# A change to a kernel

A Trainium2 kernel in Tile. Each change is traced through the code before it is run; then its result is given, and at the end why.

## The inputs

From the reference program:

~~~python
kernel_name = 'mk_adj_resnorm_d2_adj_256_42c066'
~~~

The reference program's inputs, by name, type and shape:

~~~text
x: float32 [16, 1024, 256]
adj: float32 [16, 1024, 1024]
L0_gnn_W: float32 [256, 256]
L0_gnn_a1: float32 [256]
L0_gnn_a2: float32 [256]
L0_gnn_g1: float32 [1024]
L0_gnn_b1: float32 [1024]
L0_gnn_g2: float32 [1024]
L0_gnn_b2: float32 [1024]
L0_gnn_g3: float32 [256]
L0_gnn_b3: float32 [256]
L1_gnn_W: float32 [4, 256, 256]
L1_gnn_w1: float32 [4, 256]
L1_gnn_b1: float32 [4]
L1_gnn_w2: float32 [4, 256]
L1_gnn_b2: float32 [4]
L1_gnn_alpha: float32 [4]
L1_gnn_bias: float32 [4, 256]
~~~

## The kernel

This version passes the check below. Parts that the changes do not touch are left out, as marked.

~~~python
from contextlib import ExitStack
import concourse.bass as bass
import concourse.tile as tile
from concourse import mybir
from concourse.masks import make_identity
from concourse._compat import with_exitstack
F32 = mybir.dt.float32
BF16 = mybir.dt.bfloat16
F32R = mybir.dt.float32r
FP16 = mybir.dt.float16
I32 = mybir.dt.int32
U32 = mybir.dt.uint32
AF = mybir.ActivationFunctionType
ALU = mybir.AluOpType
AX = mybir.AxisListType
PSUM = bass.MemoryType.PSUM
P = 128
EPS = 1e-5
SLOPE = 0.2
E1 = 1.718281828459045
# ... lines 21 to 44 left out
):
    nc = tc.nc
    B, N, F = x.shape
    H = W.shape[0]
    K = N // P
    C = F // P
    HALF = 512
    NH = N // HALF
    KH = HALF // P
    cpool = ctx.enter_context(tc.tile_pool(name="cpool", bufs=1))
    dpool = ctx.enter_context(tc.tile_pool(name="dpool", bufs=1, space=bass.MemoryType.DRAM))
    ident = cpool.tile([P, P], F32, name="ident")
# ... lines 57 to 59 left out
    vecs = cpool.tile([P, P], F32, name="vecs")
    s3 = cpool.tile([P, C], F32, name="s3")
    t3 = cpool.tile([P, C], F32, name="t3")
    h_dram = [dpool.tile([P, C, N], F32, name=f"h_dram_{b}") for b in range(B)]
    wh_dram = [dpool.tile([P, K, F], F32, name=f"wh_dram_{b}") for b in range(B)]
# ... lines 65 to 71 stand in the diff
        def __init__(self):
            self.b = 0
            self.mark = cpool.tile([1, 1], F32, name="mark")
# ... lines 75 to 85 left out
    casts = Casts()
    F1, F2 = F + 1, F + 2
# ... lines 88 to 95 stand in the diff
    ones16 = cpool.tile([P, P], BF16, name="ones16")
    nc.vector.memset(ones16, 1.0)
    tri16 = cpool.tile([P, P], BF16, name="tri16")
# ... lines 99 to 109 left out
    with tc.tile_pool(name="ipool", bufs=1) as ipool:
# ... lines 111 to 121 left out
    W1s = cpool.tile([P, C, H, F], F32, name="W1s")
    bias1 = cpool.tile([P, H, F], F32, name="bias1")
    fb_bc = cpool.tile([P, 2 * H], F32, name="fb_bc")
    al_bc = cpool.tile([P, H], F32, name="al_bc")
# ... lines 126 to 132 stand in the diff
    nc.scalar.copy(ones_r, ones)
    def vectors1(wp, wps):
        for fc in range(C):
            nc.sync.dma_start(
                W1s[:, fc], W[:, fc * P : (fc + 1) * P, :].rearrange("h p o -> p h o")
# ... lines 138 to 152 left out
        mc = wp.tile([P, 2 * H], F32, name="mc")
        nc.vector.tensor_scalar(mc, pc, 1.0 / F, None, ALU.mult)
# ... lines 155 to 160 stand in the diff
        nc.sync.dma_start(fb_bc[:, 0:H], lb1.partition_broadcast(P))
        nc.sync.dma_start(fb_bc[:, H : 2 * H], lb2.partition_broadcast(P))
        nc.sync.dma_start(al_bc, alpha.partition_broadcast(P))
        nc.vector.tensor_scalar(om_bc, al_bc, -1.0, 1.0, ALU.mult, ALU.add)
        nc.vector.memset(neg1, -1.0)
    with ExitStack() as l0:
        mpool = l0.enter_context(tc.tile_pool(name="mpool", bufs=2))
        spool = l0.enter_context(tc.tile_pool(name="spool", bufs=1))
        qpool = l0.enter_context(tc.tile_pool(name="qpool", bufs=1))
# ... lines 170 to 177 left out
        F2 = F + 2
        FX = F2 + 2 * H
        with tc.tile_pool(name="apool", bufs=1) as apool, tc.tile_pool(
            name="aps", bufs=2, space=PSUM
        ) as aps, tc.tile_pool(name="aps_w", bufs=4, space=PSUM) as aps_w:
# ... lines 183 to 187 left out
            rows = apool.tile([P, P], F32, name="rows")
# ... lines 189 to 228 left out
            KK = 2
            for b in range(B):
                wx = apool.tile([P, K, FX], F32, tag="wx", name=f"wx_{b}", bufs=3)
                for kk in range(K // KK):
                    px = aps.tile([P, KK, C, P], F32, tag="px", name=f"px0_{b}_{kk}")
# ... lines 234 to 242 left out
                    for k in range(KK):
# ... lines 244 to 247 left out
                                start=(fc == 0), stop=(fc == C - 1),
                            )
# ... lines 250 to 256 stand in the diff
                    load_x(b + 6)
                if b == 1:
# ... lines 259 to 270 left out
        with tc.tile_pool(name="bpool", bufs=1) as bpool, tc.tile_pool(
            name="bps", bufs=2, space=PSUM
        ) as bps, tc.tile_pool(name="bps_t", bufs=2, space=PSUM) as bps_t:
# ... lines 274 to 446 left out
        with tc.tile_pool(name="wk", bufs=1) as wk, tc.tile_pool(
            name="ps_a", bufs=4, space=PSUM
        ) as ps_a, tc.tile_pool(name="ps_s", bufs=2, space=PSUM) as ps_s:
            mn3 = wk.tile([P, B * NH, C], F32, name="mn3")
# ... lines 451 to 470 left out
            def divisors(b):
# ... lines 472 to 479 left out
                rd[b] = wk.tile([P, N], F32, tag="rd", name=f"rd_{b}", bufs=2)
# ... lines 481 to 489 left out
            acc = {}
            def aggregate(b, hf, k):
                for oc in range(C):
                    if k == 0:
                        acc[b, hf, oc] = ps_a.tile([P, HALF], F32, tag="a", name=f"pa_{b}_{hf}_{oc}")
                    nc.tensor.matmul(
                        acc[b, hf, oc],
                        wh[b][:, k, oc * P : (oc + 1) * P],
                        ems[b, k][:, hf * HALF : (hf + 1) * HALF],
                        start=(k == 0),
                        stop=(k == K - 1),
                    )
            def store(b, hf):
# ... lines 503 to 520 stand in the diff
                    nc.sync.dma_start(h_dram[b], hb[b])
            for k in range(K):
# ... lines 523 to 525 left out
            for b in range(B):
                for n in range(NH * K):
# ... lines 528 to 538 left out
                        store(b, 0)
                    if n % 2 == 0 and b + 1 < B:
# ... lines 541 to 546 stand in the diff
                    load(b + 2)
            store(B - 1, NH - 1)
            mv3 = wk.tile([P, C, 2], F32, name="mv3")
            var3 = wk.tile([P, C], F32, name="var3")
            nc.vector.tensor_reduce(mv3[:, :, 0], mn3.rearrange("p n c -> p c n"), AX.X, ALU.add)
# ... lines 552 to 563 left out
    def dense(arm):
        for fc in range(C):
            nc.sync.dma_start(
                W1s[:, fc], W[:, fc * P : (fc + 1) * P, :].rearrange("h p o -> p h o")
            )
        mpool = arm.enter_context(tc.tile_pool(name="mpool", bufs=2))
        xpool = arm.enter_context(tc.tile_pool(name="xpool", bufs=2))
        h2pool = arm.enter_context(tc.tile_pool(name="h2pool", bufs=1))
# ... lines 572 to 580 stand in the diff
        ps_v = arm.enter_context(tc.tile_pool(name="ps_v", bufs=1, space=PSUM))
        ps_f = arm.enter_context(tc.tile_pool(name="ps_f", bufs=1, space=PSUM))
        ps_s = arm.enter_context(tc.tile_pool(name="ps_s", bufs=2, space=PSUM))
        class Graph:
            def __init__(self, b):
                self.b = b
                self.A, self.g, self.w = {}, {}, {}
# ... lines 588 to 598 stand in the diff
                )
                nc.vector.tensor_scalar(
                    hv, hv, s3[:, oc : oc + 1], t31[:, oc : oc + 1], ALU.mult, ALU.add
                )
                nc.vector.scalar_tensor_tensor(hv, m, 1.0, hv, ALU.min, ALU.max)
            def share(self, k):
                if k == 0:
                    self.pf = ps_f.tile([P, K, 2 * H], F32, tag="f", name=f"pf_{self.b}")
# ... lines 607 to 630 left out
            def scale(self, k):
                xk = self.x[:, k, :]
                nc.vector.tensor_scalar(
                    xk, xk, self.rs[:, 1, k : k + 1], self.rs[:, 2, k : k + 1], ALU.mult, ALU.add
                )
# ... lines 636 to 642 stand in the diff
                nc.vector.tensor_tensor(
# ... lines 644 to 646 left out
                f2 = self.f[:, :, H : 2 * H]
# ... lines 648 to 661 left out
            def total(self):
                b = self.b
                t = pk.tile([P, 4, F], F32, tag="hm", name=f"t_{b}", bufs=1)
# ... lines 665 to 667 left out
                px = ps_s.tile([P, F], F32, tag="s", name=f"pX_{b}")
                nc.tensor.matmul(px, ones, t[:, 0], start=True, stop=True)
                self.X = pk.tile([P, F], F32, tag="X", name=f"X_{b}", bufs=2)
# ... lines 671 to 717 left out
                ar = pk.tile([H * K, P], F32, tag="ar", name=f"ar_{self.b}", bufs=2)
# ... lines 719 to 721 left out
                self.A[h] = pk.tile([P, N], F32, tag="A", name=f"A_{self.b}_{h}", bufs=3)
# ... lines 723 to 763 left out
                self.sT = pk.tile([P, C, P], F32, tag="sT", name=f"sT_{self.nm}", bufs=3)
# ... lines 765 to 782 left out
                g.acc[pair] = pk.tile([P, 2, F], F32, tag="acc", name=f"acc_{nm}", bufs=5)
# ... lines 784 to 849 left out
        last, pv, ready = None, None, None
        for u, (g, h, hf) in enumerate(units):
# ... lines 852 to 886 left out
    with ExitStack() as l1:
        xpool = l1.enter_context(tc.tile_pool(name="x1pool", bufs=3))
        hpool = l1.enter_context(tc.tile_pool(name="hpool", bufs=1))
        pk = l1.enter_context(tc.tile_pool(name="pk", bufs=1))
        ps_u = l1.enter_context(tc.tile_pool(name="ps_u", bufs=3, space=PSUM))
        ps_t = l1.enter_context(tc.tile_pool(name="ps_t", bufs=1, space=PSUM))
        ps_v = l1.enter_context(tc.tile_pool(name="ps_v", bufs=2, space=PSUM))
        ps_s = l1.enter_context(tc.tile_pool(name="ps_s", bufs=2, space=PSUM))
        TW = P + 2 * H
        IW = pk.tile([P, C, TW], F32, name="IW")
        for oc in range(C):
            nc.vector.tensor_copy(IW[:, oc, 0:P], ident)
        nc.vector.tensor_copy(IW[:, :, P:TW], WW)
        QR = (H + 1) * QB
# ... lines 901 to 916 left out
        nc.vector.memset(bits[:, QB - 1 : QB], -float(1 << (QB - 1)))
        every = pk.tile([P, 1], I32, name="every")
        nc.vector.memset(every, (1 << QB) - 1)
# ... lines 920 to 935 stand in the diff
        add16 = pk.tile([P, K, NB + 1], BF16, name="add16")
        nc.vector.tensor_copy(add16, add)
        cols = pk.tile([P, K, NQ], FP16, name="cols")
        jj = pk.tile([P, K, NQ], I32, tag="pi", name="jj", bufs=1)
# ... lines 940 to 946 left out
        nc.vector.tensor_reduce(in16, ident.rearrange("p (r q) -> p r q", q=8), AX.X, ALU.add)
        in16h = pk.tile([P, 16], FP16, name="in16h")
# ... lines 949 to 959 stand in the diff
        nc.vector.memset(act, 0.0)
        lanes = pk.tile([P, 16, 8], FP16, name="lanes")
        for i in range(16):
            nc.vector.memset(lanes[:, i], float(i))
        wl = pk.tile([P, H, F], F32, tag="rw", name="wl", bufs=2)
# ... lines 965 to 980 stand in the diff
        class Lists:
            def __init__(self, b):
                self.b, self.rw = b, {}
# ... lines 984 to 990 stand in the diff
                for k in range(K):
                    for q in range(KH):
                        nc.tensor.matmul(
                            self.pc[:, k, q, :], self.rw[hf][:, q, k * P : (k + 1) * P],
                            add16[:, hf * KH + q, :], start=True, stop=True,
# ... lines 996 to 1003 stand in the diff
                    self.wd[:, :, hf * n : (hf + 1) * n].rearrange("p k (q n) -> p k q n", q=KH),
                    self.pc[:, :, :, 0:NB],
                )
                nc.vector.tensor_reduce(self.wl[:, hf], self.pc[:, :, :, NB], AX.X, ALU.add)
# ... lines 1008 to 1023 left out
            def placed(self):
# ... lines 1025 to 1029 left out
                self.hi = pk.tile([P, K, NQ], FP16, tag="hi", name=f"hi_{b}", bufs=1)
                nc.vector.tensor_tensor(self.hi, pp[:, 0:K, :], pi, ALU.subtract)
                nc.vector.tensor_copy(low[:, :, 0:NQ], pi)
            def low(self, part):
# ... lines 1034 to 1037 left out
                    self.B[hf] = pk.tile([P, KH * 6, 16, 8], FP16, tag="rw", name=f"B_{self.b}_{hf}", bufs=2)
                k0 = 2 * (part % 2)
                nc.vector.tensor_tensor(
                    self.B[hf][:, 6 * k0 : 6 * k0 + 12],
                    low[:, 2 * part : 2 * part + 2].rearrange("p k (g q) -> p (k g) q", q=8)
                    .unsqueeze(2).to_broadcast([P, 12, 16, 8]),
                    lanes.unsqueeze(1).to_broadcast([P, 12, 16, 8]), ALU.is_equal,
# ... lines 1045 to 1132 stand in the diff
            for i, (q, level) in enumerate(places):
                OF[q].append((name, i))
        class Chunk:
# ... lines 1136 to 1149 stand in the diff
                    out=self.xc[:, i, :], out_offset=None, in_=xe_dram[g.b % 2],
                    in_offset=bass.IndirectOffsetOnAxis(ap=g.l.ix[:, c : c + 1], axis=0),
                )
            def weigh(self):
                n, xc, g = self.n, self.xc, self.g
                q0, q1 = self.places[0][0], self.places[-1][0]
# ... lines 1156 to 1158 left out
                wi = flat.bitcast(I32)[:, a : a + (n - 1) * step + 1 : step]
                mi = pk.tile([P, n, QB], I32, tag="mi" + self.big, name=f"mi_{self.nm}", bufs=2)
                nc.vector.tensor_tensor(
                    mi, wi.unsqueeze(2).to_broadcast([P, n, QB]),
# ... lines 1163 to 1191 stand in the diff
                )
        class Graph:
            def __init__(self, b):
# ... lines 1195 to 1197 left out
                self.c = {name: Chunk(self, name) for name in CHUNKS}
            def load_h(self):
                b = self.b
                self.h = hpool.tile([P, C, N], F32, tag="h", name=f"h_{b}")
# ... lines 1202 to 1213 stand in the diff
            def exps(self, oc, hf):
                hv = self.h[:, oc, hf * HALF : (hf + 1) * HALF]
                self.m = pk.tile([P, HALF], F32, tag="hm", name=f"hm_{self.b}_{oc}_{hf}", bufs=2)
# ... lines 1217 to 1222 left out
            def elu(self, oc, hf):
                hv = self.h[:, oc, hf * HALF : (hf + 1) * HALF]
# ... lines 1225 to 1232 left out
            def residual(self, k):
                if k == 0:
                    self.fs = pk.tile([P, K, C, 2 * H], F32, tag="fs", name=f"fs_{self.b}", bufs=2)
                    self.mv = pk.tile([P, 2, K], F32, tag="mv", name=f"mv_{self.b}", bufs=2)
                xk = self.x[:, k, 0:F]
                nc.vector.tensor_tensor_reduce(
                    out=xk, in0=self.pz[k][:, :, 0:P], in1=xk.rearrange("p (c f) -> p c f", c=C),
                    scale=1.0, scalar=0.0,
# ... lines 1241 to 1264 left out
            def scale(self, k):
                xk = self.x[:, k, 0:F]
                nc.scalar.activation(
                    xk, xk, AF.Identity, bias=self.rs[:, 2, k : k + 1], scale=self.rs[:, 1, k : k + 1]
                )
# ... lines 1270 to 1276 stand in the diff
                )
                nc.vector.tensor_tensor(
                    self.f, self.f, fb_bc.unsqueeze(1).to_broadcast([P, K, 2 * H]), ALU.add
# ... lines 1280 to 1293 stand in the diff
                k = 4 * part
                nc.vector.tensor_tensor(
                    self.xs[:, 2 * part : 2 * part + 2], self.x[:, k : k + 2], self.x[:, k + 2 : k + 4], ALU.add
                )
            def total(self):
                px = self.px = ps_s.tile([1, F], F32, tag="s", name=f"pX_{self.b}")
# ... lines 1300 to 1318 stand in the diff
                    nc.tensor.matmul(
                        pu[0:QR, 0:F], c.w[:, k].rearrange("p h q -> p (h q)"), c.xc[:, k, 0:F],
                        start=(i == 0), stop=(i == len(OF[q]) - 1),
                    )
            def gather_last(self):
                self.pu = ps_s.tile([P, F], F32, tag="s", name=f"pul_{self.b}")
# ... lines 1325 to 1331 stand in the diff
                self.pt = ps_s.tile([P, C, H, QB], F32, tag="s", name=f"ptl_{self.b}")
                for fc in range(C):
                    nc.tensor.matmul(
                        self.pt[:, fc].rearrange("p h q -> p (h q)"),
# ... lines 1336 to 1338 left out
            def turned_last(self):
                self.sl = pk.tile([P, C, H, QB], F32, tag="sTl", name=f"sTl_{self.b}", bufs=2)
                nc.scalar.copy(self.sl, self.pt)
        HP = 2
        class Unit:
# ... lines 1344 to 1348 left out
            def gather(self, n):
                f, new = self.first, {(0, 0): (0, 1), (0, 1): (2,), (1, 1): (3, 4)}.get((self.hp, n), ())
                if (self.hp, n) == (0, 0):
                    f.pu = {}
                if new:
# ... lines 1354 to 1360 stand in the diff
                if self.hp == 0:
                    f.z = pk.tile([P, NB], F32, tag="z", name=f"z_{self.nm}", bufs=3)
                for i, n in ((0, 2), (2, 1)) if self.hp == 0 else ((3, 2),):
                    nc.vector.reciprocal(f.z[0:QR, i : i + n], f.pu[i, "sums"][0:QR, 0:n])
# ... lines 1365 to 1370 left out
            def turn(self):
                self.pt = ps_t.tile([P, NB, H, QB], F32, tag="t", name=f"pt_{self.nm}")
                for i in range(NB):
                    nc.tensor.matmul(
                        self.pt[:, i].rearrange("p h q -> p (h q)"),
                        self.first.s[0:QR, i, self.hp * P : (self.hp + 1) * P],
                        MX[0:QR].rearrange("p h q -> p (h q)"), start=True, stop=True,
                    )
            def turned(self):
                f, u = self.first, self.it
# ... lines 1381 to 1390 stand in the diff
                    for fc in range(C):
                        nc.tensor.matmul(
                            self.pv[:, hh, :], self.first.sT[:, fc, self.hp * HP + hh, :],
                            W1s[:, fc, self.hp * HP + hh, :],
# ... lines 1395 to 1404 left out
            def sum(self):
                g, it, nm, v = self.g, self.it, self.nm, self.v2
                if self.hp == 0:
                    g.acc = pk.tile([P, HP, F], F32, tag="acc", name=f"acc_{nm}", bufs=2)
# ... lines 1409 to 1414 left out
                self.mv = pk.tile([P, 2], F32, tag="omv", name=f"omv_{nm}", bufs=5)
# ... lines 1416 to 1443 left out
            def close(self):
                if self.hp == 1:
                    nc.scalar.activation(
                        self.o, self.o, AF.Identity, bias=self.rs[:, 2:3], scale=self.rs[:, 1:2]
# ... lines 1448 to 1454 stand in the diff
            'lh': -29, ('rw', 0): -29, ('rw', 1): -28, ('words', 0): -27, ('words', 1):
            -22, 'used': -20, 'places': -20, 'low': (-18, -18, -17, -16), 'high': (-19,
            -15), 'higher': -14, 'pick': -14, 'order': -11, 'lx': -23, 'spans': -12,
            'norm': -11, 'scale': (-11, -11), 'table': -9, 'spread': -10, 'total': -9,
# ... lines 1459 to 1474 stand in the diff
            def each(f, *n):
                return lambda: f(*n)
            def turned(n, f, then, *args):
                first[n] += [each(f, *args)]
# ... lines 1479 to 1510 left out
            for part in range(2):
                early[AT["scale"][part] + 1] += [each(g.halve, part)]
            turned(AT["total"], g.total, g.totalled)
            after[AT["total"] + 1] += [g.store_total]
# ... lines 1515 to 1522 stand in the diff
            return early, first, after, late
        graphs = [Graph(b) for b in range(B)]
# ... lines 1525 to 1603 left out
~~~

## The check

Each version is built for the chip and then run in the instruction-level simulator with its race detector on. The run must end, and the outputs must be finite and agree with the reference within bounds. A version can fail by a data race, a semaphore race, a deadlock, NaN or inf, wrong values, a read of memory that it has not written, or a refusal by the build. The simulator fills memory that was never written with NaN and refuses most reads of bytes that still belong to an earlier tile. Tile gives a tile its slot at its first write; tiles of one tag take their slots in the order in which the code first writes them, while other ready work may be reordered; a deadlock over slots is found when the kernel is built.

## Change 1, to the kernel above

~~~diff
--- before.py
+++ after.py
@@ -65,7 +65,7 @@
     th_dram = dpool.tile([B, N], F32, name="th_dram")
     ec_dram = dpool.tile([B, N], F32, name="ec_dram")
     u_dram = [dpool.tile([N // P, H, 125], F32, name=f"u_dram_{b}") for b in range(B)]
-    v_dram = [dpool.tile([N // P, H, 3], F32, name=f"v_dram_{b}") for b in range(B)]
+    v_dram = [dpool.tile([H, N // P, 3], F32, name=f"v_dram_{b}") for b in range(B)]
     a_dram = [dpool.tile([H, N], F32, name=f"a_dram_{b}") for b in range(B)]
     adj16 = [dpool.tile([N, N], BF16, name=f"adj16_{b}") for b in range(B)]
     class Casts:
@@ -88,8 +88,9 @@
     assert K == 8 and H == 4
     QB, NB = 25, 5
     NQ = K * NB + 1
-    LEVELS = [4] + [2] * 6 + [1] * (NQ - 7)
-    WB = F + 2 * H
+    LEVELS = [1] * (NQ - 1) + [3]
+    LO = 2
+    WB = F1 + 2 * H
     XW = WB + NQ
     FAINT = 1.0e-20
     xe_dram = [dpool.tile([N + 2, XW], F32, name=f"xe_dram_{i}") for i in range(2)]
@@ -126,7 +127,7 @@
     om_bc = cpool.tile([P, H], F32, name="om_bc")
     neg1 = cpool.tile([P, 1], F32, name="neg1")
     WW = cpool.tile([P, C, 2 * H], F32, name="WW")
-    xw = cpool.tile([P, B, K, 2 * H], F32, name="xw")
+    xw_dram = [dpool.tile([N, 2 * H], F32, name=f"xw_dram_{b}") for b in range(B)]
     ones = cpool.tile([P, P], F32, name="ones")
     nc.vector.memset(ones, 1.0)
     ones_r = cpool.tile([P, P], F32R, name="ones_r")
@@ -155,6 +156,9 @@
         nc.vector.tensor_tensor(
             WW, WW, mc.unsqueeze(1).to_broadcast([P, C, 2 * H]), ALU.subtract
         )
+    def shifted1():
+        nc.sync.dma_start(W1s[1:P, 0], W[:, 0 : P - 1, :].rearrange("h p o -> p h o"))
+        nc.sync.dma_start(W1s[:, 1], W[:, P - 1 : F - 1, :].rearrange("h p o -> p h o"))
     def parameters1():
         nc.sync.dma_start(bias1, bias.partition_broadcast(P))
         nc.vector.tensor_scalar(bias1, bias1, 1.0, None, ALU.add)
@@ -250,7 +254,7 @@
                         nc.vector.tensor_copy(wx[:, kk * KK + k, :], pw)
                 nc.sync.dma_start(wh_dram[b], wx[:, :, 0:F])
                 nc.vector.tensor_copy(eT[:, b], wx[:, :, F:F2])
-                nc.gpsimd.tensor_copy(xw[:, b], wx[:, :, F2:FX])
+                nc.sync.dma_start(xw_dram[b].rearrange("(k p) w -> p k w", p=P), wx[:, :, F2:FX])
                 if b % 3 == 1 and b < 12:
                     casts.behind(eT[0:1, b, 0, 0:1])
                 if b + 6 < B:
@@ -503,18 +507,21 @@
                 if hf == 0:
                     hb[b] = wk.tile([P, C, N], F32, tag="hb", name=f"hb_{b}", bufs=2)
                 half = slice(hf * HALF, (hf + 1) * HALF)
+                part = hb[b].rearrange("p c (k q) -> p c k q", k=K)[:, :, :, hf * P // 2 : (hf + 1) * P // 2]
                 n = b * NH + hf
                 sums3 = wk.tile([P, C], F32, tag="sums3", name=f"sums3_{b}_{hf}", bufs=2)
                 for oc in range(C):
                     nc.vector.tensor_tensor_reduce(
-                        out=hb[b][:, oc, half], in0=acc[b, hf, oc], in1=rd[b][:, half], scale=1.0,
+                        out=part[:, oc].rearrange("p k q -> p q k"),
+                        in0=acc[b, hf, oc].rearrange("p (q k) -> p q k", k=K),
+                        in1=rd[b][:, half].rearrange("p (q k) -> p q k", k=K), scale=1.0,
                         scalar=0.0, op0=ALU.mult, op1=ALU.add, accum_out=sums3[:, oc : oc + 1],
                     )
                 nc.vector.tensor_scalar(mn3[:, n, :], sums3, -1.0 / HALF, None, ALU.mult)
                 for oc in range(C):
-                    dist = wk.tile([P, HALF], BF16, tag="dist", name=f"dist_{b}_{hf}_{oc}", bufs=2)
+                    dist = wk.tile([P, K, P // 2], BF16, tag="dist", name=f"dist_{b}_{hf}_{oc}", bufs=2)
                     nc.scalar.activation(
-                        dist, hb[b][:, oc, half], AF.Square, bias=mn3[:, n, oc : oc + 1], scale=1.0,
+                        dist, part[:, oc], AF.Square, bias=mn3[:, n, oc : oc + 1], scale=1.0,
                         accum_out=sq3[:, n, oc : oc + 1],
                     )
                 if hf == NH - 1:
@@ -541,6 +548,8 @@
                         weights(b + 1, n // 2)
                     if n == 2 and b + 2 < B:
                         queries(b + 2)
+                    if n == 3 and b == 4:
+                        shifted1()
                 if b + 1 < B:
                     divisors(b + 1)
                 if b + 2 < B:
@@ -572,9 +581,9 @@
         def load1(b):
             xt = xpool.tile([P, K, F], F32, tag="x", name=f"x2_{b}")
             nc.sync.dma_start(xt, x[b].rearrange("(k p) f -> p k f", p=P))
-            ht = h2pool.tile([P, C, N], F32, tag="h", name=f"h2_{b}")
-            nc.sync.dma_start(ht, h_dram[b])
-            return xt, ht
+            xw = xpool.tile([P, K, 2 * H], F32, tag="xw", name=f"xw2_{b}")
+            nc.sync.dma_start(xw, xw_dram[b].rearrange("(k p) w -> p k w", p=P))
+            return xt, xw
         pk = arm.enter_context(tc.tile_pool(name="pk", bufs=1))
         ps_u = arm.enter_context(tc.tile_pool(name="ps_u", bufs=3, space=PSUM))
         ps_g = arm.enter_context(tc.tile_pool(name="ps_g", bufs=1, space=PSUM))
@@ -588,11 +597,18 @@
                 self.S, self.acc, self.mr = {}, {}, {}
             def load(self):
                 b = self.b
-                self.x, self.h = load1(b)
+                self.x, self.xw = load1(b)
+                self.h = h2pool.tile([P, C, N], F32, tag="hn", name=f"hn2_{b}")
                 self.mt = mask(mpool, b, "mt2")
                 self.mv = pk.tile([P, K, 2], F32, tag="mv", name=f"mv_{b}", bufs=2)
             def elu(self, oc):
                 hv = self.h[:, oc, :]
+                hp = h2pool.tile([P, N], F32, tag="h", name=f"h2_{self.b}_{oc}")
+                nc.sync.dma_start(hp, h_dram[self.b][:, oc])
+                nc.scalar.copy(
+                    hv.rearrange("p (q k) -> p q k", k=K),
+                    hp.rearrange("p (k q) -> p q k", k=K),
+                )
                 m = pk.tile([P, N], F32, tag="hm", name=f"hm_{self.b}_{oc}", bufs=1)
                 nc.scalar.activation(
                     m, hv, AF.Exp, bias=t3[:, oc : oc + 1], scale=s3[:, oc : oc + 1]
@@ -636,7 +652,7 @@
             def factors(self):
                 b = self.b
                 self.f = pk.tile([P, K, 2 * H], F32, tag="f", name=f"f_{b}", bufs=2)
-                nc.vector.tensor_tensor(self.f, self.pf, xw[:, b], ALU.add)
+                nc.vector.tensor_tensor(self.f, self.pf, self.xw, ALU.add)
                 nc.vector.tensor_tensor(
                     self.f, self.f, self.rs[:, 1].unsqueeze(2).to_broadcast([P, K, 2 * H]), ALU.mult
                 )
@@ -920,16 +936,19 @@
         add = pk.tile([P, K, NB + 1], F32, name="add")
         pick = pk.tile([P, NB, QB], F32, name="pick")
         nc.vector.tensor_tensor(
-            pick, ident[:, 0 : NB * QB].rearrange("p (n q) -> p n q", n=NB),
+            pick, ident[:, LO : LO + NB * QB].rearrange("p (q n) -> p n q", n=NB),
             bits.unsqueeze(1).to_broadcast([P, NB, QB]), ALU.mult,
         )
         nc.vector.tensor_reduce(add[:, 0, 0:NB], pick, AX.X, ALU.add)
         nc.vector.tensor_copy(
             add[:, 1:K, 0:NB], add[:, 0, 0:NB].unsqueeze(1).to_broadcast([P, K - 1, NB])
         )
+        rest = pk.tile([P, 3], F32, name="rest")
+        nc.vector.tensor_copy(rest[:, 0:LO], ident[:, 0:LO])
+        nc.vector.tensor_copy(rest[:, LO:3], ident[:, P - 1 : P])
         last = pk.tile([P, K, 3], F32, name="last")
         nc.vector.tensor_tensor(
-            last, ident[:, NB * QB : P].unsqueeze(1).to_broadcast([P, K, 3]),
+            last, rest.unsqueeze(1).to_broadcast([P, K, 3]),
             bits[:, 0 : 3 * K].rearrange("p (k q) -> p k q", q=3), ALU.mult,
         )
         nc.vector.tensor_reduce(add[:, :, NB], last, AX.X, ALU.add)
@@ -949,11 +968,11 @@
         nc.vector.tensor_copy(in16h, in16)
         far = pk.tile([P, 24], FP16, name="far")
         for i in range(24):
-            nc.vector.memset(far[:, i : i + 1], float(2048 + P + 16 * i))
-        rows = pk.tile([P, 9, 8], F32, name="rows")
+            nc.vector.memset(far[:, i : i + 1], float(2048 + 16 * i))
+        rows = pk.tile([P, 8, 8], F32, name="rows")
         nc.vector.memset(rows, float(N))
         nc.vector.memset(rows[0:1, 0:NB, :], float(N + 1))
-        nc.vector.memset(rows[0:1, 6, 0:1], float(N + 1))
+        nc.vector.memset(rows[0:1, NB, 0:1], float(N + 1))
         low = pk.tile([P, K, 48], FP16, name="low")
         nc.vector.memset(low, 99.0)
         act = pk.tile([P, K + 1, NQ], BF16, name="act")
@@ -965,16 +984,12 @@
         nc.sync.dma_start(wl, W[:, F - 1, :].partition_broadcast(P))
         for fc in range(C):
             nc.vector.tensor_tensor(W1s[:, fc], W1s[:, fc], wl, ALU.subtract)
-        nc.sync.dma_start(W1s[P - 1 : P, C - 1], bias1[0:1])
-        FW = 1 + 2 * H
-        fws = [pk.tile([P, K, FW + NQ], F32, name=f"fw_{i}") for i in range(2)]
-        for i in range(2):
-            nc.vector.memset(fws[i][:, :, 0:1], 1.0)
+        nc.sync.dma_start(W1s[0:1, 0], bias1[0:1])
         xr = [pk.tile([1, XW], F32, name=f"xr_{i}") for i in range(2)]
         for i in range(2):
-            nc.vector.memset(xr[i][:, F - 1 : F], float(N) / E1)
-            nc.vector.memset(xr[i][:, F : F + H], 0.0)
-            nc.vector.memset(xr[i][:, F + H : WB], FAINT)
+            nc.vector.memset(xr[i][:, 0:1], float(N) / E1)
+            nc.vector.memset(xr[i][:, F1 : F1 + H], 0.0)
+            nc.vector.memset(xr[i][:, F1 + H : WB], FAINT)
             nc.vector.tensor_copy(
                 xr[i].bitcast(I32)[:, WB:XW], every[0:1].to_broadcast([1, NQ])
             )
@@ -984,7 +999,7 @@
             def load_rows(self, hf):
                 self.rw[hf] = pk.tile([P, KH, N], BF16, tag="rw", name=f"rw_{self.b}_{hf}", bufs=2)
                 nc.sync.dma_start(
-                    self.rw[hf], adj16[self.b].rearrange("(q p) j -> p q j", p=P)[:, hf * KH : (hf + 1) * KH]
+                    self.rw[hf], adj16[self.b].rearrange("(p q) j -> p q j", q=K)[:, hf * KH : (hf + 1) * KH]
                 )
             def words(self, hf):
                 self.pc = ps_s.tile([P, K, KH, NB + 1], F32, tag="s", name=f"pc_{self.b}_{hf}")
@@ -996,8 +1011,8 @@
                         )
             def worded(self, hf):
                 if hf == 0:
-                    self.fw = fws[self.b % 2]
-                    self.wd = self.fw.bitcast(I32)[:, :, FW : FW + NQ]
+                    self.wt = pk.tile([P, K, NQ], F32, tag="wd", name=f"wd_{self.b}", bufs=2)
+                    self.wd = self.wt.bitcast(I32)
                     self.wl = pk.tile([P, 2, K], F32, tag="wl", name=f"wl_{self.b}", bufs=2)
                 n = KH * NB
                 nc.scalar.copy(
@@ -1045,88 +1060,74 @@
                 )
             def high(self, part):
                 if part == 0:
-                    self.A = pk.tile([P, 8, K, NQ], FP16, tag="hA", name=f"hA_{self.b}", bufs=1)
+                    self.A = pk.tile([P, 8, K, NQ - 1], FP16, tag="hA", name=f"hA_{self.b}", bufs=1)
                 for i in range(4 * part, 4 * part + 4):
                     nc.vector.scalar_tensor_tensor(
-                        self.A[:, i], self.hi, float(2048 + 16 * i), cols, ALU.is_equal, ALU.mult
+                        self.A[:, i], self.hi[:, :, 0 : NQ - 1], float(2048 + 16 * i),
+                        cols[:, :, 0 : NQ - 1], ALU.is_equal, ALU.mult,
                     )
             def higher(self):
-                b = self.b
-                a1 = self.A1 = pk.tile([P, 8, K, 8], FP16, tag="hA1", name=f"hA1_{b}", bufs=1)
-                a2 = self.A2 = pk.tile([P, 16, K], FP16, tag="hA2", name=f"hA2_{b}", bufs=1)
-                for i in range(8):
-                    nc.vector.scalar_tensor_tensor(
-                        a1[:, i], self.hi[:, :, 0:8], float(2048 + P + 16 * i), cols[:, :, 0:8],
-                        ALU.is_equal, ALU.mult,
-                    )
-                nc.vector.tensor_tensor(
-                    a2, self.hi[:, :, 0].unsqueeze(1).to_broadcast([P, 16, K]),
-                    far[:, 8:24].unsqueeze(2).to_broadcast([P, 16, K]), ALU.is_equal,
-                )
-                nc.vector.tensor_tensor(
-                    a2, a2, cols[:, :, 0].unsqueeze(1).to_broadcast([P, 16, K]), ALU.mult
+                q = NQ - 1
+                a2 = self.A2 = pk.tile([P, 24, K], FP16, tag="hA2", name=f"hA2_{self.b}", bufs=1)
+                nc.vector.tensor_tensor(
+                    a2, self.hi[:, :, q].unsqueeze(1).to_broadcast([P, 24, K]),
+                    far.unsqueeze(2).to_broadcast([P, 24, K]), ALU.is_equal,
+                )
+                nc.vector.tensor_tensor(
+                    a2, a2, cols[:, :, q].unsqueeze(1).to_broadcast([P, 24, K]), ALU.mult
                 )
             def pick(self):
-                po = self.po = ps_s.tile([P, 408], F32, tag="s", name=f"po_{self.b}")
-                for g in range(NB + 3):
-                    q0 = (0, 8, 16, 24, 32, 0, 40, 0)[g]
-                    out = po[:, (64 * g if g < 7 else 392) : (64 * (g + 1) if g < 6 else (392 if g == 6 else 408))]
+                po = self.po = ps_s.tile([P, 344], F32, tag="s", name=f"po_{self.b}")
+                for g in range(NB + 1):
                     for k in range(K):
-                        if g < 5:
-                            mv = self.A[:, :, k, q0 : q0 + 8].rearrange("p a q -> p q a")
-                        elif g == 5:
-                            mv = self.A1[:, :, k, :].rearrange("p a q -> p q a")
-                        elif g == 6:
-                            mv = self.A[:, :, k, NQ - 1]
+                        if g < NB:
+                            out = po[:, 64 * g : 64 * (g + 1)]
+                            mv = self.A[:, :, k, 8 * g : 8 * g + 8].rearrange("p a q -> p q a")
                         else:
-                            mv = self.A2[:, :, k]
+                            out, mv = po[:, 320:344], self.A2[:, :, k]
                         nc.tensor.matmul(
-                            out, self.B[k // KH][:, 6 * (k % KH) + q0 // 8].rearrange("p r q -> p (r q)"), mv,
+                            out, self.B[k // KH][:, 6 * (k % KH) + g].rearrange("p r q -> p (r q)"), mv,
                             start=(k == 0), stop=(k == K - 1),
                         )
             def picked(self):
                 b, po = self.b, self.po
-                t = pk.tile([P, 6, 8, 8], F32, tag="hm", name=f"ptt_{b}", bufs=2)
-                V = pk.tile([P, 9, 8], FP16, tag="V", name=f"V_{b}", bufs=1)
-                nc.vector.tensor_tensor(
-                    t, po[:, 0:384].rearrange("p (g q a) -> p g q a", g=6, q=8),
-                    in8.unsqueeze(1).unsqueeze(3).to_broadcast([P, 6, 8, 8]), ALU.mult,
+                t = pk.tile([P, NB, 8, 8], F32, tag="hm", name=f"ptt_{b}", bufs=2)
+                V = pk.tile([P, 8, 8], FP16, tag="V", name=f"V_{b}", bufs=1)
+                nc.vector.tensor_tensor(
+                    t, po[:, 0:320].rearrange("p (g q a) -> p g q a", g=NB, q=8),
+                    in8.unsqueeze(1).unsqueeze(3).to_broadcast([P, NB, 8, 8]), ALU.mult,
                 )
                 with nc.allow_low_precision(reason="one whole number and zeros"):
-                    nc.vector.tensor_reduce(V[:, 0:6], t.rearrange("p g q a -> p g a q"), AX.X, ALU.add)
-                nc.vector.tensor_scalar(V[:, 6], po[:, 384:392], in8[:, 0:1], None, ALU.mult)
+                    nc.vector.tensor_reduce(
+                        V[:, 0:NB], t.rearrange("p g q a -> p g a q"), AX.X, ALU.add
+                    )
                 nc.vector.tensor_scalar(
-                    V[:, 7:9].rearrange("p g a -> p (g a)"), po[:, 392:408], in8[:, 0:1], None, ALU.mult
-                )
-                self.E = pk.tile([P, 9, 8, 16], FP16, tag="E", name=f"E_{b}", bufs=1)
+                    V[:, NB:8].rearrange("p g a -> p (g a)"), po[:, 320:344], in8[:, 0:1], None, ALU.mult
+                )
+                self.E = pk.tile([P, 8, 8, 16], FP16, tag="E", name=f"E_{b}", bufs=1)
                 nc.vector.tensor_tensor(
                     self.E.rearrange("p g a r -> p (g a) r"),
-                    V.rearrange("p g a -> p (g a)").unsqueeze(2).to_broadcast([P, 72, 16]),
-                    in16h.unsqueeze(1).to_broadcast([P, 72, 16]), ALU.mult,
+                    V.rearrange("p g a -> p (g a)").unsqueeze(2).to_broadcast([P, 64, 16]),
+                    in16h.unsqueeze(1).to_broadcast([P, 64, 16]), ALU.mult,
                 )
             def order(self):
-                self.pl = ps_s.tile([P, 9, 8], F32, tag="s", name=f"pl_{self.b}")
-                for g in range(9):
+                self.pl = ps_s.tile([P, 8, 8], F32, tag="s", name=f"pl_{self.b}")
+                for g in range(8):
                     nc.tensor.matmul(
                         self.pl[:, g], self.E[:, g].rearrange("p a r -> p (a r)"), in8h,
                         start=True, stop=True,
                     )
             def indices(self):
-                self.ix = pk.tile([P, 72], U32, tag="ix", name=f"ix_{self.b}", bufs=2)
+                self.ix = pk.tile([P, 64], U32, tag="ix", name=f"ix_{self.b}", bufs=2)
                 nc.vector.tensor_tensor(
                     self.ix, self.pl.rearrange("p g q -> p (g q)"),
                     rows.rearrange("p g q -> p (g q)"), ALU.add,
                 )
         def index(q, level):
-            if level == 0:
-                return q if q < NQ - 1 else 48
-            return 40 + q if level == 1 else 56 + 8 * (level - 2)
-        CHUNKS = {"l": [(NQ - 1, 0)]}
+            return q if q < NQ - 1 else NQ - 1 + 8 * level
+        CHUNKS = {"l": [(NQ - 1, level) for level in range(LEVELS[-1])]}
         for u in range(K):
             CHUNKS[u] = [(NB * u + i, 0) for i in range(NB)]
-        CHUNKS["m"] = [(i, 1) for i in range(NB)]
-        CHUNKS["n"] = [(0, 2), (0, 3)]
-        CHUNKS["o"] = [(NB, 1), (NB + 1, 1)]
         assert sum(len(c) for c in CHUNKS.values()) == sum(LEVELS)
         OF = {q: [] for q in range(NQ)}
         for name, places in CHUNKS.items():
@@ -1136,14 +1137,14 @@
             def __init__(self, g, name):
                 self.g, self.nm, self.places = g, f"{g.b}_{name}", CHUNKS[name]
                 self.n = len(self.places)
-                self.big = "5" if self.n > 2 else "2"
+                self.big = str(self.n)
                 self.u = K if name == "l" else self.places[0][0] // NB
             def fetch(self, i):
                 g = self.g
                 if i == 0:
                     self.xc = pk.tile(
                         [P, self.n, XW], F32, tag="xc" + self.big, name=f"xc_{self.nm}",
-                        bufs=6 if self.n > 2 else 3,
+                        bufs=6 if self.n == NB else 2,
                     )
                 c = index(*self.places[i])
                 nc.gpsimd.indirect_dma_start(
@@ -1163,29 +1164,24 @@
                     ibits.unsqueeze(1).to_broadcast([P, n, QB]), ALU.bitwise_and,
                 )
                 w = self.w = pk.tile(
-                    [P, n, H + 1, QB], F32, tag="w" + self.big, name=f"w_{self.nm}", bufs=4
+                    [P, n, H + 1, QB], F32, tag="w" + self.big, name=f"w_{self.nm}", bufs=4 if n == NB else 2
                 )
                 nc.scalar.copy(w[:, :, H, :], mi)
                 A = g.A[self.u]
                 if self.u == K:
-                    nc.vector.memset(w[:, 0, 0:H, QB - 1 : QB], 0.0)
+                    nc.vector.memset(w[:, :, 0:H, QB - 1 : QB], 0.0)
                     nc.vector.tensor_tensor(
-                        w[:, 0, 0:H, 0 : 3 * K].rearrange("p h (k q) -> p h k q", q=3),
-                        A.rearrange("p k h q -> p h k q"),
-                        xc[:, 0, F : F + H].unsqueeze(2).unsqueeze(3).to_broadcast([P, H, K, 3]),
-                        ALU.mult,
+                        w[:, :, 0:H, 0 : 3 * K], A.unsqueeze(1).to_broadcast([P, n, H, 3 * K]),
+                        xc[:, :, F1 : F1 + H].unsqueeze(3).to_broadcast([P, n, H, 3 * K]), ALU.mult,
                     )
                 else:
-                    i0 = q0 % NB
-                    av = A.rearrange("p h (n q) -> p n h q", n=NB)
-                    av = av[:, i0 : i0 + n] if q0 != q1 else av[:, i0 : i0 + 1].to_broadcast([P, n, H, QB])
                     nc.vector.tensor_tensor(
-                        w[:, :, 0:H, :], av,
-                        xc[:, :, F : F + H].unsqueeze(3).to_broadcast([P, n, H, QB]), ALU.mult,
+                        w[:, :, 0:H, :], A.rearrange("p h (n q) -> p n h q", n=NB),
+                        xc[:, :, F1 : F1 + H].unsqueeze(3).to_broadcast([P, n, H, QB]), ALU.mult,
                     )
                 nc.vector.tensor_tensor(
                     w[:, :, 0:H, :], w[:, :, 0:H, :],
-                    xc[:, :, F + H : WB].unsqueeze(3).to_broadcast([P, n, H, QB]), ALU.max,
+                    xc[:, :, F1 + H : WB].unsqueeze(3).to_broadcast([P, n, H, QB]), ALU.max,
                 )
                 nc.vector.tensor_tensor(
                     w[:, :, 0:H, :], w[:, :, 0:H, :], mi.unsqueeze(2).to_broadcast([P, n, H, QB]), ALU.mult
@@ -1202,12 +1198,18 @@
                 nc.sync.dma_start(self.h, h_dram[b])
             def load_x(self):
                 b = self.b
-                self.x = xpool.tile([P, K, F], F32, tag="x", name=f"x1_{b}")
-                nc.sync.dma_start(self.x, x[b].rearrange("(k p) f -> p k f", p=P))
+                self.xf = xpool.tile([P, K, WB], F32, tag="x", name=f"x1_{b}")
+                self.x = self.xf[:, :, 1:F1]
+                nc.vector.memset(self.xf[:, :, 0:1], 1.0)
+                nc.sync.dma_start(self.x, x[b].rearrange("(p k) f -> p k f", k=K))
+                self.xw = pk.tile([P, K, 2 * H], F32, tag="xw", name=f"xw_{b}", bufs=2)
+                nc.sync.dma_start(self.xw, xw_dram[b].rearrange("(p k) w -> p k w", k=K))
             def rows(self, u):
                 if u == K:
-                    self.A[u] = pk.tile([P, K, H, 3], F32, tag="Al", name=f"A_{self.b}_l", bufs=2)
-                    nc.sync.dma_start(self.A[u], v_dram[self.b].partition_broadcast(P))
+                    self.A[u] = pk.tile([P, H, 3 * K], F32, tag="Al", name=f"A_{self.b}_l", bufs=2)
+                    nc.sync.dma_start(
+                        self.A[u], v_dram[self.b].rearrange("h k q -> h (k q)").partition_broadcast(P)
+                    )
                 else:
                     self.A[u] = pk.tile([P, H, NB * QB], F32, tag="A", name=f"A_{self.b}_{u}", bufs=3)
                     nc.sync.dma_start(self.A[u], u_dram[self.b][u].partition_broadcast(P))
@@ -1270,7 +1272,7 @@
             def factors(self):
                 b = self.b
                 self.f = pk.tile([P, K, 2 * H], F32, tag="f", name=f"f_{b}", bufs=2)
-                nc.vector.tensor_tensor(self.f, self.fs[:, :, 0], xw[:, b], ALU.add)
+                nc.vector.tensor_tensor(self.f, self.fs[:, :, 0], self.xw, ALU.add)
                 nc.vector.tensor_tensor(self.f, self.f, self.fs[:, :, 1], ALU.add)
                 nc.vector.tensor_tensor(
                     self.f, self.f, self.rs[:, 1].unsqueeze(2).to_broadcast([P, K, 2 * H]), ALU.mult
@@ -1280,14 +1282,18 @@
                 )
             def raised(self):
                 b, f2 = self.b, self.f[:, :, H : 2 * H]
-                nc.scalar.activation(self.l.fw[:, :, 1 : 1 + H], f2, AF.Exp)
-                nc.scalar.activation(self.l.fw[:, :, 1 + H : FW], f2, AF.Exp, scale=SLOPE)
+                nc.scalar.activation(self.xf[:, :, F1 : F1 + H], f2, AF.Exp)
+                nc.scalar.activation(self.xf[:, :, F1 + H : WB], f2, AF.Exp, scale=SLOPE)
                 self.e = pk.tile([P, K, H], F32, tag="e", name=f"e_{b}", bufs=2)
                 nc.scalar.activation(self.e, self.f[:, :, 0:H], AF.Exp, scale=1.0 - SLOPE)
+                self.e2 = pk.tile([P, H, K], F32, tag="e2", name=f"e2_{b}", bufs=2)
+                nc.scalar.copy(self.e2, self.e.rearrange("p k h -> p h k"))
             def table(self):
-                rows = xe_dram[self.b % 2][0:N, :].rearrange("(k p) w -> p k w", p=P)
-                nc.sync.dma_start(rows[:, :, 0 : F - 1], self.x[:, :, 0 : F - 1])
-                nc.sync.dma_start(rows[:, :, F - 1 : XW], self.l.fw)
+                rows = xe_dram[self.b % 2][0:N, :]
+                nc.sync.dma_start(
+                    rows.rearrange("(k p) w -> p k w", p=P)[:, :, WB:XW], self.l.wt
+                )
+                nc.sync.dma_start(rows.rearrange("(p k) w -> p k w", k=K)[:, :, 0:WB], self.xf)
             def halve(self, part):
                 if part == 0:
                     self.xs = pk.tile([P, 4, F], F32, tag="xs", name=f"xs_{self.b}", bufs=1)
@@ -1300,19 +1306,26 @@
                 for k in range(4):
                     nc.tensor.matmul(px, ones[:, 0:1], self.xs[:, k], start=(k == 0), stop=(k == 3))
             def totalled(self):
-                nc.scalar.mul(xr[self.b % 2][:, 0 : F - 1], self.px[:, 0 : F - 1], 1.0 / E1)
+                nc.scalar.mul(xr[self.b % 2][:, 1:F], self.px[:, 0 : F - 1], 1.0 / E1)
             def store_total(self):
                 nc.sync.dma_start(xe_dram[self.b % 2][N + 1 : N + 2, :], xr[self.b % 2])
             def spread(self):
-                self.pb = ps_s.tile([K * H, P], F32, tag="s", name=f"pA_{self.b}")
-                nc.tensor.transpose(self.pb, self.e.rearrange("p k h -> p (k h)"), ident)
+                self.pb = ps_s.tile([K * H, 2, P], F32, tag="s", name=f"pA_{self.b}")
+                nc.tensor.transpose(self.pb[:, 0], self.e.rearrange("p k h -> p (k h)"), ident)
+                nc.tensor.transpose(self.pb[:, 1], self.e2.rearrange("p h k -> p (h k)"), ident)
             def spreaded(self):
+                n = NB * QB
                 self.ar = pk.tile([K * H, P], F32, tag="ar", name=f"ar_{self.b}", bufs=2)
-                nc.scalar.copy(self.ar, self.pb)
+                nc.scalar.copy(
+                    self.ar[:, 0:n].rearrange("p (n q) -> p q n", n=NB),
+                    self.pb[:, 0, LO : LO + n].rearrange("p (q n) -> p q n", n=NB),
+                )
+                nc.scalar.copy(self.ar[:, n : n + LO], self.pb[:, 1, 0:LO])
+                nc.scalar.copy(self.ar[:, n + LO : P], self.pb[:, 1, P - 1 : P])
             def store_rows(self):
                 n = NB * QB
                 nc.sync.dma_start(u_dram[self.b].rearrange("k h q -> (k h) q"), self.ar[:, 0:n])
-                nc.sync.dma_start(v_dram[self.b].rearrange("k h q -> (k h) q"), self.ar[:, n:P])
+                nc.sync.dma_start(v_dram[self.b].rearrange("h k q -> (h k) q"), self.ar[:, n:P])
             def gather(self, pu, q):
                 for i, (name, k) in enumerate(OF[q]):
                     c = self.c[name]
@@ -1325,7 +1338,7 @@
                 self.gather(self.pu, NQ - 1)
             def gathered(self):
                 z = pk.tile([P, 1], F32, tag="zl", name=f"zl_{self.b}", bufs=2)
-                nc.vector.reciprocal(z[0:QR], self.pu[0:QR, F - 1 : F])
+                nc.vector.reciprocal(z[0:QR], self.pu[0:QR, 0:1])
                 self.s = pk.tile([P, F], F32, tag="sl", name=f"sl_{self.b}", bufs=1)
                 nc.vector.tensor_scalar(self.s[0:QR], self.pu[0:QR, 0:F], z[0:QR], None, ALU.mult)
             def turn_last(self):
@@ -1354,7 +1367,7 @@
                     pu = ps_u.tile([P, 2, F], F32, tag="u", name=f"pu_{self.nm}_{new[0]}")
                 for i in new:
                     f.pu[i] = pu[:, i - new[0]]
-                    f.pu[i, "sums"] = pu[:, :, F - 1]
+                    f.pu[i, "sums"] = pu[:, :, 0]
                     self.g.gather(f.pu[i], NB * self.it + i)
             def invert(self):
                 f = self.first
@@ -1381,10 +1394,12 @@
                 if self.hp == 0:
                     f.sT = pk.tile([P, C, H, P], F32, tag="sT", name=f"sT_{self.nm}", bufs=2)
                 nc.scalar.copy(
-                    f.sT[:, self.hp, :, 0 : NB * QB].rearrange("p h (n q) -> p n h q", n=NB), self.pt
+                    f.sT[:, self.hp, :, LO : LO + NB * QB].rearrange("p h (q n) -> p n h q", n=NB), self.pt
                 )
                 if self.hp == 1:
-                    nc.scalar.copy(f.sT[:, :, :, NB * QB : P], self.g.sl[:, :, :, 3 * u : 3 * u + 3])
+                    sl = self.g.sl[:, :, :, 3 * u : 3 * u + 3]
+                    nc.scalar.copy(f.sT[:, :, :, 0:LO], sl[:, :, :, 0:LO])
+                    nc.scalar.copy(f.sT[:, :, :, P - 1 : P], sl[:, :, :, LO:3])
             def linear(self):
                 self.pv = ps_v.tile([P, HP, F], F32, tag="v", name=f"pv_{self.nm}")
                 for hh in range(HP):
@@ -1448,7 +1463,7 @@
                     )
             def store(self):
                 if self.hp == 1:
-                    nc.sync.dma_start(out[self.g.b, self.it * P : (self.it + 1) * P, :], self.o)
+                    nc.sync.dma_start(out[self.g.b].rearrange("(p k) f -> p k f", k=K)[:, self.it, :], self.o)
         NU = K * (H // HP)
         EARLY = 30
         AT = {
@@ -1459,16 +1474,10 @@
             'mean': (-17, -14), 'elu': (-26, -25, -24, -23), 'turn': (-22, -21, -19,
             -19, -18, -17, -15, -15), 'gather': -4, 'turn last': 0,
         }
-        FETCH = {
-            'l': (-7,), 0: (-7, -6, -6, -6, -6), 'm': (-6, -6, -5, -5, -4), 'n': (-4,
-            -4), 1: (-4, -3, -3, -3, -3), 'o': (-2, -2), 2: (-1, -1, 0, 0, 0), 3: (1, 1,
-            1, 1, 2), 4: (2, 3, 3, 3, 3), 5: (3, 4, 4, 4, 5), 6: (5, 5, 6, 6, 7), 7: (7,
-            8, 8, 8, 10),
-        }
-        WEIGH = {
-            'l': -5, 0: -3, 'm': -2, 'n': -1, 1: 0, 'o': 0, 2: 2, 3: 4, 4: 6, 5: 8, 6:
-            10, 7: 12,
-        }
+        FETCH = {u: (2 * u - 6,) * 3 + (2 * u - 5,) * 2 for u in range(K)}
+        FETCH['l'] = (-7,) * 3
+        WEIGH = {u: 2 * u - 2 for u in range(1, K)}
+        WEIGH.update({'l': -5, 0: -3})
         def side(g):
             early, first, after, late = ({n: [] for n in range(-EARLY, NU)} for _ in range(4))
             lists = g.l
@@ -1515,8 +1524,7 @@
             for name, c in g.c.items():
                 for i, n in enumerate(FETCH[name]):
                     after[n] += [each(c.fetch, i)]
-                if name in ("l", 0) or isinstance(name, int):
-                    after[WEIGH[name] - 2] += [each(g.rows, c.u)]
+                after[WEIGH[name] - 2] += [each(g.rows, c.u)]
                 late[WEIGH[name]] += [c.weigh]
             turned(AT["gather"], g.gather_last, g.gathered)
             turned(AT["turn last"], g.turn_last, g.turned_last)
~~~

### Trace

**Step 1. The hunks in order.**
- `v_dram` becomes `[H, N // P, 3]`.
- `LEVELS` becomes forty 1s and a 3. `LO = 2` is new. `WB = F1 + 2 * H`, and `XW` follows.
- `xw` leaves SBUF for `xw_dram[b]`, written by DMA from `wx`.
- `shifted1` reloads `W1s` one row later, and is called at `b == 4`, `n == 3`.
- `store(b, hf)` writes `hb` with permuted columns, and `dist` follows.
- The dense arm gets tags "xw", "hn" and "h", and un-permutes h.
- `pick`, `rest`, `last`, `far` and `rows` are rebuilt around partitions 0, 1 and 127.
- `fws` is removed. `xr` is filled at new columns.
- `load_rows`, `worded`, `higher`, `pick`, `picked`, `order`, `indices`, `index` and `CHUNKS` lose the second levels, and `high` its last column.
- `weigh`, `load_x`, `rows`, `factors`, `raised`, `table`, `totalled`, `spread`, `store_rows`, `gathered`, `turned`, the final store and the schedules follow the new layout.

**Step 2. Node order in the second layer.** Does h agree with x? In `store`, half hf has columns j = hf*512 + 8q + k, and these go to position k*128 + hf*64 + q. Column 0 goes to 0, column 9 to 129, and column 1023 (hf=1, q=63, k=7) to 7*128+127. Chunk k, lane p therefore holds node 8p+k. `load_x` reads "(p k) f", the same node, and `xw` and `out` use "(p k)" too. Output and inputs of `tensor_tensor_reduce` are all [P, 64, 8]. The orders agree.

**Step 3. The dense arm.** `hv` viewed "(q k)" receives `hp` viewed "(k q)", so position k*128+q returns to node 8q+k. `load1` reads `xw_dram` as "(k p)", which is how it was written. This closes.

**Step 4. W1s.** F = 256, since `C = F // P` and both row slices cover C = 2. `W1s[1:P, 0]` takes W rows 0..126, `W1s[:, 1]` takes rows 127..254, and `W1s[0:1, 0]` takes `bias1`. With features at table columns 1..255 and the one at column 0, `c.xc[:, k, 0:F]` matches them row for row. The unshifted reader is in `vectors1`. Its call is not printed, but a WAR on the same tile is ordered by dependency tracking. `dense` reloads both chunks.

**Step 5. Adjacency words.** Row node 8p+q now sits in lane p. `pick` uses ident columns 2..126 as (q n), giving lane 2+5q+n. `ar[:, 0:125]` is filled "(n q)" from lanes 2+5q+n, and `sT` columns 2..126 are written "(q n)". `rest` covers lanes 0, 1 and 127. `v_dram` rows are (h k), from the transpose of `e2` in the same order, and `A[K]` is [P, H, 24]. Operands in the 'l' branch of `weigh` are [P, 3, H, 24]. Consistent.

**Step 6. Pick and indices.** `po` is 344 fp32, or 1376 bytes, within one bank. Groups 0..4 fill 0..319 and `A2` fills 320..343. V is 8 by 8. `index(40, level)` gives 40, 48 and 56, all below 64. `pb` is 1 KiB per partition, and each transpose has its own columns. `OF[40]` has three entries from the chunk "l".

**Step 7. Tags.** "xc3", "w3" and "mi3" hold the 'l' chunk, and "xc5", "w5" and "mi5" the others. `bufs` agrees for all tiles of one tag. The flat stride lines in `weigh` are left out, so nothing rests on them.

**Step 8. The table rows 0..N-1.** XW = 265 + 41 = 306. `xf` has column 0 by memset, 1..256 by the x DMA, and 257..264 by `raised`. `table` writes 0:265 from `xf` and 265:306 from `self.l.wt`. Each column is covered once, and the two destinations are disjoint.

**Step 9. The total row, N+1.** Is `xr[i]`, shape [1, 306], covered likewise? The writers are:
- `xr[i][:, 0:1]` writes column 0.
- `nc.scalar.mul(xr[self.b % 2][:, 1:F], ...)` writes columns 1..255.
- `xr[i][:, F1 : F1 + H]` writes 257..260.
- `xr[i][:, F1 + H : WB]` writes 261..264.
- `xr[i].bitcast(I32)[:, WB:XW]` writes 265..305.

Column F = 256 has no writer. Before the change the ranges were 0..254, 255, 256..259, 260..263 and 264..304, with no gap. The new width keeps feature 255 at column 256, and `totalled` stops at F.

**Step 10. Is the gap read?** `store_total` issues `nc.sync.dma_start(xe_dram[self.b % 2][N + 1 : N + 2, :], xr[self.b % 2])`, the whole tile of 306 elements. The 4 bytes at byte offset 1024 of partition 0 are read. `xr` belongs to pool `pk`, opened after the pools of `l0` closed, so those bytes were either never written or still belong to an earlier tile. The initialisation lines of `xr` are all printed, and so are `totalled` and `store_total`.

**Step 11. Would a consumer hide it?** The matmul takes `xc[:, k, 0:F]` and `weigh` takes columns from F1 on, so column 256 of a gathered row has no printed use. Output values would not be spoiled, but the DMA's own read in step 10 comes first.

**Step 12. Remaining places.** Row N of the table is written in lines left out. FETCH and WEIGH have matching lengths: 5 per numbered chunk, 3 for 'l'. Rows are loaded at WEIGH-2, at -7 for 'l', after `store_rows` by the shape of the schedule; DRAM tiles are tracked in any case.

**Step 13. Weighing.** The layout change agrees with itself throughout. One fault stands: element 256 of each `xr` tile is read by the first `store_total` with no write before it, on every schedule. The forecast is a refused read of unwritten or stale bytes. The remaining doubt is whether the copy of an otherwise unused element is checked.

Verdict before the run: it reads memory that it has not written, or goes out of bounds (chance of passing: 10 in 100).

### Result

The version read memory that it had not written, or went out of bounds.

~~~text
RuntimeError: Attempt to read data for sbuf tensor xr_0_5390 (id: 820) accessed memory that's potentially conflicting with
  - wh_14_4887 (line 270, id: 728)
~~~

## Trying a fix

Steps 9 and 10 found this: the message's `xr_0` is the first `xr` tile, whose column 256 has no writer, and the stale bytes belong to `wh_14`. `totalled` must fill that column; `px` already holds feature 255's total, matching the table's other rows.

~~~diff
--- before.py
+++ after.py
@@ -1307,5 +1307,5 @@
                     nc.tensor.matmul(px, ones[:, 0:1], self.xs[:, k], start=(k == 0), stop=(k == 3))
             def totalled(self):
-                nc.scalar.mul(xr[self.b % 2][:, 1:F], self.px[:, 0 : F - 1], 1.0 / E1)
+                nc.scalar.mul(xr[self.b % 2][:, 1:F1], self.px, 1.0 / E1)
             def store_total(self):
                 nc.sync.dma_start(xe_dram[self.b % 2][N + 1 : N + 2, :], xr[self.b % 2])
~~~

With columns 1..256 written by `totalled`, the writers of `xr` cover all 306 columns before `store_total`. `px` is [1, F] and its matmuls write every column, so both sides hold 256 elements and no space is added. The refusal came at the first such store, so a later fault in the gathers, the weights or the left-out row N could still show; the layout as traced makes that less likely. Chance of passing: 86 in 100.

The patched version passed the check.

The run confirms that filling column 256 ends the refusal and that no second fault shows in the check; the patched version was not run on a chip. The patch cures the fault: `totalled` now stores feature 255's total, and no printed overlap or part of the change is given up. "The refusal came at the first such store" is likely only, since the message names tensors and no instruction.

## Why change 1 failed

The deciding rule, from the check, is that most reads of bytes still belonging to an earlier tile are refused, this DMA's among them, whether or not a consumer uses the value. Before the change the writers of `xr` met without a gap: feature 255 had no column of its own there. On a chip the stale word would be copied to the table; by the printed consumers it would go unused (not run).

The trace in hindsight. Steps 9 and 10 decided it. Recounted, the widths 306 and 305, byte 1024, 1376 bytes for `po`, and positions 129 and 7*128+127 hold. One detail of step 12 is wrong: `WEIGH` holds a single number per chunk, so only `FETCH` has the lengths 5 and 3. Step 1 is loose on `far` and `rows`: they hold index constants, and only `pick`, `rest` and `last` are rebuilt around partitions 0, 1 and 127. Step 1 is also wrong that `load_rows` and `worded` lose the second levels: the first now takes the adjacency rows as "(p q)", and the second writes the words to a tile of its own. Nothing in the forecast rests on any of these. The result settles the doubt of step 13, for an element that no printed consumer uses is checked, and the alternative of step 10, for the bytes counted as an earlier tile's. Step 4 rested on an unprinted call of `vectors1`, step 7 left the stride lines of `weigh` open, and step 12 took the order after `store_rows` from the shape of the schedule. The patched version passed with all of these as they were, so none of them hid a fault that the check sees.

To carry over. When a change widens or shifts the columns of a row that several partial writes assemble, list each writer's range for every tile stored as such a row and look for a gap before the whole-tile DMA. An element that no consumer uses is still read by that DMA.
